# A change to a kernel

A Trainium2 kernel in raw Bass. Each change is traced through the code before it is run; then its result is given, and at the end why.

## The inputs

From the reference program:

~~~python
kernel_name = 'mk_adaln_ffn_d4_seqx_r8_746b77'
~~~

The reference program's inputs, by name, type and shape:

~~~text
x: float32 [64, 32, 512]
itok_B_8_3872: int32 [64]
itok_B_1_14: int32 [64]
itok_B_0_7: int32 [64]
itok_B_9_3973: int32 [64]
L0_cond_log_dt: float32 [32]
L0_cond_C: float32 [32, 64, 2]
L0_cond_log_A_real: float32 [32, 64]
L0_cond_A_imag: float32 [32, 64]
L0_cond_D: float32 [32]
L0_ffn_weight_fp8: float8_e4m3fn [512, 512]
L0_ffn_weight_scale: float32 [1]
L1_cond_weight: float32 [16, 512, 512]
L1_ffn_w1: float32 [1376, 512]
L1_ffn_w2: float32 [1376, 512]
L1_ffn_w3: float32 [512, 1376]
L2_cond_W: float32 [512, 512]
L2_cond_Wr: float32 [8, 512]
L2_cond_A: float32 [8, 16, 512]
L2_cond_B: float32 [8, 512, 16]
L2_ffn_Wq: float32 [64, 512]
L2_ffn_Wr: float32 [48, 64]
L2_ffn_aux_keys: float32 [128, 64]
L2_ffn_aux_values: float32 [128, 512]
L2_ffn_Wvd: float32 [32, 512]
L2_ffn_Wvu: float32 [512, 32]
L2_ffn_Wu1: float32 [128, 512]
L2_ffn_bu1: float32 [128]
L2_ffn_Wu2: float32 [1, 128]
L2_ffn_bu2: float32 [1]
L2_ffn_gate_w1: float32 []
L2_ffn_gate_bias: float32 []
L2_ffn_log_rel: float32 [128]
L3_cond_conv_w: float32 [1, 1, 5]
L3_ffn_W: float32 [512, 512]
L3_ffn_b: float32 [512]
L3_ffn_A: float32 [512, 32]
L3_ffn_Bmat: float32 [32, 512]
L3_ffn_LiMEs: float32 [8, 32]
~~~

## The kernel

This version passes the check below. Parts that the changes do not touch are left out, as marked.

~~~python
import numpy as np
import concourse.bass as bass
from concourse import mybir
from contextlib import ExitStack
f32 = mybir.dt.float32
f16 = mybir.dt.float16
bf16 = mybir.dt.bfloat16
i32 = mybir.dt.int32
u8 = mybir.dt.uint8
u16 = mybir.dt.uint16
ALU = mybir.AluOpType
ACT = mybir.ActivationFunctionType
AX = mybir.AxisListType
P = 128
NB, S, D = 64, 32, 512
TOK = NB * S
DC = D // P
TB = 4
TW = TOK // TB
NT = TW // P
TT = TOK // P
MODES = 64
LA, LC = 16, 32
PAD = P
KROW = PAD + D
GH = 2
HG = S // GH
ADAPT = 16
GB = 4
GX = 8
NGR = (NB + ADAPT * (GB - 1)) // GB
HID = 1376
HCH = [min(P, HID - P * c) for c in range((HID + P - 1) // P)]
NH = len(HCH)
E, R = 8, 16
BOT, RDIM, NSLOT, VB = 64, 48, 128, 32
RANK = 32
BLK = 64
HALF = 1408
SENT = 6
CMULT = LC + LA
ANCH = TOK // 2
# ... lines 43 to 46 left out
BOUNDS = ((NF4[:-1] + NF4[1:]) * np.float32(0.5)).astype(np.float32)
STEPS = (NF4[1:] - NF4[:-1]).astype(np.float32)
STEEP = 2.0 ** 40
ROUND = float(1.5 * 2 ** 23)
# ... lines 51 to 53 left out
TWO_PI = 2 * np.pi
PI_A = float(np.float32(6.28125))
PI_B = float(np.float32(np.round((TWO_PI - 6.28125) * 2 ** 21) / 2 ** 21))
PI_C = float(np.float32(TWO_PI - 6.28125 - PI_B))
C_ID = 0
C_MUL = C_ID + P
C_IOTA = C_MUL + CMULT
C_L = C_IOTA + P
C_PCOL = C_L + DC
C_BND = C_PCOL + 1
C_COLS = C_BND + len(BOUNDS)
def constants():
    c = np.zeros((P, C_COLS), np.float32)
    c[:, C_ID:C_ID + P] = np.eye(P)
    c[:, C_MUL:C_MUL + CMULT] = np.concatenate([np.arange(LC), LC * np.arange(LA)])
    c[:, C_IOTA:C_IOTA + P] = np.arange(P)
    p = np.arange(P)[:, None]
    c[:, C_L:C_L + DC] = np.arange(DC) * P + p
    c[:, C_PCOL] = np.arange(P)
    c[:, C_BND:] = -BOUNDS * np.float32(STEEP)
    diag = (np.arange(NB)[:, None] == (np.arange(TOK) // S)[None, :]).astype(np.float32)
    return c, diag
def build(nc, A, out):
    ctx = ExitStack()
    with ctx:
        def sb(name, shape, dt=f32):
            return ctx.enter_context(nc.sbuf_tensor(name, shape, dt))
        ps = ctx.enter_context(nc.psum_tensor("ps", [P, 8, 512], f32))
        kpad = nc.dram_tensor("kpad", [S, KROW], f32, kind="Internal")
        xkeep = nc.dram_tensor("xkeep", [P, DC, TOK], f32, kind="Internal")
        X = sb("X", [P, DC, TOK])
        Yp = sb("Yp", [P, DC * TOK + GB * S])
        Up = sb("Up", [P, DC, TOK + (GB - 1) * S])
        yf = Yp[:, 0:DC * TOK]
        Y = yf.rearrange("p (c n) -> p c n", c=DC)
        uf = Up[:, :, :].rearrange("p c n -> p (c n)")
        uc = uf[:, 0:DC * TOK].rearrange("p (c n) -> p c n", c=DC)
        T = sb("T", [P, 2, GH, D])
# ... lines 92 to 96 left out
        def chunk(wf, c):
            return wf[:, c * DC * P:c * DC * P + DC * HCH[c]].rearrange("p (k h) -> p k h", k=DC)
# ... lines 99 to 108 left out
        NTR = LC + 2 * LA
# ... lines 110 to 122 left out
        NS = len(strips)
# ... lines 124 to 143 left out
        NWS, WSINC = 3, [16, 32, 16]
        WS = [[w3f[:, o + c * D:o + (c + 1) * D] for c in range(k)] for o, k in ((DC * D, DC), (2 * DC * D, DC - 1), (0, DC))]
        WS[1].append(w1f[:, (NH - 3) * DC * P:(NH - 2) * DC * P])
        NG = 4
        gslot = ps[:, 0:NG, :].rearrange("p b (c n) -> p b c n", c=DC)
        l2w = w2f[:, 0:2048].rearrange("p (c o) -> p c o", c=DC)
        rawf = raw[:, :, :].rearrange("p a b -> p (a b)")
# ... lines 151 to 153 left out
        l2b = tail[:, 1024:1536]
        l2q = tail[:, 1536:1792].rearrange("p (c o) -> p c o", c=DC)
        wvd = tail[:, 1920:2048].rearrange("p (c o) -> p c o", c=DC)
        avT = acc[:, 0:512].rearrange("p (c o) -> p c o", c=DC)
        wvu = acc[0:VB, 512:1024]
        v1 = acc[0:VB, 1024:1024 + NSLOT]
        bm2 = rawf[0:2 * RANK, 2048:2560]
        l2r = sb("l2r", [P, DC, E])
        rq48 = sb("rq48", [BOT, RDIM])
        kk = sb("kk", [BOT + 1, 2 * NSLOT])
        akT = kk[:, NSLOT:]
        bu1 = sb("bu1", [P, 1])
        wu2 = sb("wu2", [P, 1])
        gsc = sb("gsc", [P, 3])
        lan_i = sb("lan_i", [P, TT], i32)
        lan = sb("lan", [P, TT])
        lbias = sb("lbias", [P, TT, E])
        b3 = sb("b3", [P, DC])
        b8 = sb("b8", [P, E])
        lim = sb("lim", [E, RANK])
        limT = sb("limT", [RANK, E])
        lim2 = sb("lim2", [E, 2 * RANK])
        cw = sb("cw", [P, 5])
        lc_i = sb("lc_i", [P, 1], i32)
        ilen = sb("ilen", [P, 2])
        sg = [yf[:, (DC * TOK // TW - 2 + i) * TW:(DC * TOK // TW - 1 + i) * TW] for i in range(2)]
        in_y = [yf[:, i * TW:(i + 1) * TW] for i in range(DC * TOK // TW - 2)]
        in_x = [X[:, i // TB, i % TB * TW:(i % TB + 1) * TW] for i in range(DC * TB)]
        in_t = [tf[:, i * TW:(i + 1) * TW] for i in range(4)]
        UPS = [(tb, c) for pair in range(0, TB, 2) for c in range(NH) for tb in (pair, pair + 1)]
        DOWNS = [(tb, c) for tb in range(TB) for c in range(NH)]
        in_u = [Up[:, i % DC, i // DC * TW:(i // DC + 1) * TW] for i in range(2 * DC)]
        RING = len(in_y) + len(in_x) + len(in_t) + len(in_u)
        T_FIRST = RING - len(in_t)
        slots, kept_x, after = {}, [], {}
# ... lines 189 to 205 left out
        X_FIRST = min(UPS.index(n) for n in kept_x)
        X_LAST = max(DOWNS.index(n) for n in kept_x)
        free = [0]
        def cut(n, parts=P):
            a = free[0]
            free[0] += n
            assert free[0] <= DC * TOK
            return uf[0:parts, a:a + n]
        def tiles(n, k, parts=P):
            return cut(n * k, parts).rearrange("p (t k) -> p t k", t=n)
# ... lines 216 to 230 left out
        PR = w1f[:, 0:TT * NSLOT].rearrange("p (t k) -> p t k", t=TT)
        PT = w1f[:, 2048:4096]
        SL, ZA, YM = 0, RANK, 2 * RANK
# ... lines 234 to 236 left out
        zt = w2f[0:YM, 0:TOK]
# ... lines 238 to 244 left out
        wT = w3f[0:E, 2048:3072]
        ysm = w3f[hi64, 3072:3072 + 4 * 40].rearrange("p (a b) -> p a b", a=4)
        l3w = w3f[:, 3584:5632].rearrange("p (c o) -> p c o", c=DC)
        yd = yf[hi64, 0:TOK]
        G = yf[:, TOK:2 * TOK]
        tmp = [yf[:, 2 * TOK + i * TW:2 * TOK + (i + 1) * TW] for i in range(2)]
        zp = [yf[0:YM, 2 * TOK + (2 + i) * TW:2 * TOK + (3 + i) * TW] for i in range(2)]
        results = [region[:, i * TW:(i + 1) * TW] for region, k in
                   ((w1f, 4), (tf, 4), (rawf, 4), (yf[:, 3 * TOK + 2 * TW:], 2), (vf, 2)) for i in range(k)]
        zg = yf[0:2 * E, 3 * TOK:3 * TOK + TOK // 2]
        var = sb("var", [P, TT, 2])
        lv = sb("lv", [P, TT])
        lvs = sb("lvs", [P, 2])
        lrn = sb("lrn", [P, TT])
        den = sb("den", [P, TT])
        gq = sb("gq", [P, 6, TT])
        s = {}
        for n in """g_xs d_nrm m_ready m_used g_nrm d_xs p_w16 a_rk a_v2 p_rke a_kk g_pad d_wz p_va a_va p_lgt a_lgt l_l3 a_w16 d_w16 d_ak d_rmx a_fo g_x2 l_cst l_s4 l_s5 l_w0 l_u l_x l_len l_ids l_kpa l_kpb l_keep l_back l_strip0 l_strip1 l_strip2 l_strip3 l_strip4 l_raw0 l_raw1 l_wa0 l_wa1 l_wa2 l_late l_prep l_l3w
                l_sml l_diag l_bm l_out d_sl
                v_step d_ones d_zp0 d_ang a_ang d_pp p_k d_k d_w0 p_conv d_conv p_ffn0 d_x1
                d_oneh p_ord d_ord p_ad ad_out  d_dq p_qt a_qt p_gu a_silu d_h p_down d_x2
                p_prep a_v1 p_v2 p_lg d_gl a_ge d_gate p_ha a_ha p_gx d_hg p_c2 a_c2 g_xc
                p_tr d_st p_q a_q p_gup a_gu p_lr a_lr p_sc d_am a_pr a_lv p_lv a_sg d_un a_gt
                d_pn p_pt a_pt p_aux d_x3 p_za a_zt d_yd d_ys a_yg d_gex p_gb a_g d_zg p_sl d_mx g_mx d_lg3 a_e3 d_th a_mk
                d_w3 p_wt a_wt p_pm d_zp p_o d_o""".split():
            s[n] = ctx.enter_context(nc.semaphore(n))
        block = ctx.enter_context(nc.Block())
        UNITS = [(1, c) for c in range(NH)] + [(3, q) for q in range(4)]
        NU = len(UNITS)
        LEV = len(BOUNDS)
        PARTS = LEV * NU
        NCV, NF0, NAD = 10, 28, 57
        UP_A = 17
        BANKS0 = [4, 5, 0, 1, 2, 3]
        BANKS_AUX = [6, 7, 4, 5]
        BANKS3 = [4, 5, 6, 7, 2, 3]
        QB = np.cumsum([0] + [2 if k == 1 else (NH + 3) // 4 for k, _ in UNITS]).tolist()
        K_CONV = [min(max(g - 4, 0), NCV) for g in range(HG)]
        K_FFN0 = [NCV + min(2 * (n + 1), NF0) for n in range(TB * DC)]
        AD_LAST = K_FFN0[-1] + NAD
        K_AD = [K_FFN0[-1] + (a + 1) * NAD // ADAPT for a in range(ADAPT)]
        W12 = LEV * NH
        K_UP = [AD_LAST - (-(W12 - AD_LAST) * (n + 1) // UP_A) if n < UP_A else
# ... lines 288 to 290 left out
        def normed(eng, u):
            if u == 0:
                eng.wait_ge(s["g_nrm"], 1)
            else:
                eng.wait_ge(s["d_nrm"], u)
        QBANK = [6 + i % 2 if i < QB[2] else 4 + i % 4 for i in range(QB[NU])]
        def free_bank(i):
            return max([j + 1 for j in range(i) if QBANK[j] == QBANK[i]], default=0)
        def parts_of(K, i, first=0):
            return range(K[i - 1] if i else first, K[i])
        def units_between(a, b):
            return [u for u in range(NU) if a < LEV * (u + 1) <= b]
        def turns_ffn0(n):
            return units_between(K_FFN0[n - 3] if n >= 3 else 0, K_FFN0[n - 2]) if n >= 2 else []
        def turns_ad(a):
            if a == 0:
                return []
            return units_between(K_AD[a - 2] if a >= 2 else K_FFN0[-1], K_AD[a - 1]) + (
                units_between(K_AD[a - 1], K_AD[a]) if a == ADAPT - 1 else [])
        def turns_up(n):
            late = [u for u in units_between(AD_LAST, PARTS)]
            at = {u: min(next(i for i in range(RING) if K_UP[i] >= LEV * (u + 1)) + (1 if u == NU - 2 else 2), RING - 1)
                  for u in late}
            return [u for u in late if at[u] == n]
        def unit_shape(u):
            return (HCH[UNITS[u][1]], 2 * D) if UNITS[u][0] == 1 else (P, HALF)
        def acc_of(u):
            return acc if u % 2 == 0 else tf if u >= 3 else acc_early
        def banks_before(u):
            return QB[u - 1] if u >= 2 else 0
# ... lines 321 to 341 left out
        def down_bank(tb):
            return 4 - 4 * (tb % 2)
        def tok(tb):
            return slice(tb * TW, (tb + 1) * TW)
        def tile(tb, t):
            return slice(tb * TW + t * P, tb * TW + (t + 1) * P)
        @block.sync
        def _(sp):
# ... lines 350 to 407 left out
            def keep(tb):
                sp.wait_ge(s["d_x1"], (tb + 1) * DC)
                sp.dma_start(xkeep.ap()[:, :, tok(tb)], X[:, :, tok(tb)]).then_inc(s["l_keep"], 16)
            def load_adapter(a):
                w = a % NWS
                if w == 1:
                    sp.dma_start(w3f[:, 2 * DC * D:2 * DC * D + (DC - 1) * D].rearrange("p (c o) -> p c o", c=DC - 1),
                                 A["wa"][a][0:(DC - 1) * P, :].rearrange("(c p) o -> p c o", p=P)).then_inc(s["l_wa1"], 16)
                    sp.dma_start(WS[1][DC - 1], A["wa"][a][(DC - 1) * P:, :]).then_inc(s["l_wa1"], 16)
                else:
                    o = DC * D if w == 0 else 0
                    sp.dma_start(w3f[:, o:o + DC * D].rearrange("p (c o) -> p c o", c=DC),
                                 A["wa"][a].rearrange("(c p) o -> p c o", p=P)).then_inc(s[f"l_wa{w}"], 16)
# ... lines 421 to 443 left out
            for u in units_between(K_AD[-4], PARTS):
                if u + 2 < NU:
                    load_unit(u + 2)
            sp.wait_ge(s["m_ready"], 15 * NU)
            for dst, name in ((l2a, "l2a"), (l2u, "wu1"), (l2q, "wq"), (wvd, "wvd")):
                sp.dma_start(dst, A[name].rearrange("(c p) o -> p c o", p=P)).then_inc(s["l_late"], 16)
            sp.dma_start(l2b, A["l2b"]).then_inc(s["l_late"], 16)
            sp.wait_ge(s["p_qt"], QB[NU])
            sp.wait_ge(s["p_gu"], TB * NH)
            sp.dma_start(l2w, A["l2w"].rearrange("(c p) o -> p c o", p=P)).then_inc(s["l_late"], 16)
            sp.dma_start(avT, A["avT"].rearrange("(c p) o -> p c o", p=P)).then_inc(s["l_prep"], 16)
            sp.dma_start(wvu, A["wvu"]).then_inc(s["l_prep"], 16)
            sp.wait_ge(s["p_down"], X_LAST + 1)
            sp.wait_ge(s["l_keep"], 16 * TB)
            for tb in range(TB):
                sp.dma_start(X[:, :, tok(tb)], xkeep.ap()[:, :, tok(tb)]).then_inc(s["l_back"], 16)
            sp.dma_start(aT, A["l3aT"]).then_inc(s["l_l3"], 16)
            sp.dma_start(wz[:, :, ZA:YM], A["l3a"].rearrange("(c p) o -> p c o", p=P)).then_inc(s["l_l3"], 16)
            sp.dma_start(diag, A["diag"]).then_inc(s["l_diag"], 16)
            sp.dma_start(bm2[RANK:, :], A["bmat"]).then_inc(s["l_bm"], 16)
            sp.wait_ge(s["p_down"], TB * NH)
            sp.dma_start(l3w, A["l3w"].rearrange("(c p) o -> p c o", p=P)).then_inc(s["l_l3w"], 16)
            for n in range(TB * DC):
                tb, oc = n // DC, n % DC
                sp.wait_ge(s["d_o"], n + 1)
                sp.dma_start(out[oc * P:(oc + 1) * P, tok(tb)], results[n]).then_inc(s["l_out"], 16)
            sp.wait_ge(s["l_out"], 16 * TB * DC)
        @block.gpsimd
        def _(pool):
            pool.dma_start(idc_i[:, :], A["ids"].rearrange("(n a) -> n a", a=1)).then_inc(s["l_ids"], 16)
            pool.dma_start(idr_i[:, :], A["ids"].partition_broadcast(NB)).then_inc(s["l_ids"], 16)
            for dst, src in ((l2r[:, :, :], A["wr"].rearrange("(c p) o -> p c o", p=P)), (rq48[:, :], A["wrq"]),
                             (akT[0:BOT, :], A["akT"]),
                             (akT[BOT:BOT + 1, :], A["log_rel"].partition_broadcast(1)),
                             (kk[BOT:BOT + 1, 0:NSLOT], A["log_rel"].partition_broadcast(1)),
                             (bu1[:, :], A["bu1"].rearrange("(n a) -> n a", a=1)), (wu2[:, :], A["wu2"]),
                             (gsc[:, 0:1], A["gate_w1"].partition_broadcast(P)),
                             (gsc[:, 1:2], A["gate_bias"].partition_broadcast(P)),
                             (gsc[:, 2:3], A["bu2"].partition_broadcast(P)),
                             (b3[:, :], A["b3"]), (b8[:, :], A["b3row"][0:E].partition_broadcast(P)),
                             (lim[:, :], A["lim"]), (limT[:, :], A["limT"]),
                             (cw[hi64, :], A["conv_w"].partition_broadcast(NB)),
                             (lc_i[hi64, :], A["len3"].rearrange("(n a) -> n a", a=1))):
                pool.dma_start(dst, src).then_inc(s["l_sml"], 16)
            for q in range(4):
                src = A["lang"][q]
                pool.dma_start(lan_i[q * S:(q + 1) * S, :], src.partition_broadcast(S)).then_inc(s["l_sml"], 16)
            h, w = unit_shape(0)
            pool.wait_ge(s["d_rmx"], 1)
            r = raw[0:h, 0, 0:w].rearrange("p (n k) -> p n k", k=BLK)
            nc.gpsimd.tensor_tensor(r, r, rmax[0:h, 0:w // BLK].unsqueeze(2).to_broadcast([h, w // BLK, BLK]),
                                    ALU.mult).then_inc(s["g_nrm"], 1)
            pool.wait_ge(s["d_ord"], 1)
            first = [pool.value_load(order[0:1, GX + i:GX + i + 1], min_val=0, max_val=NB - 1) for i in range(8)]
            pool.wait_ge(s["d_x1"], TB * DC)
            pool.sem_inc(s["g_xs"], GX - GB + 1)
            for i, b in enumerate(first):
                pool.tensor_copy(Y[:, :, (GX + i) * S:(GX + i + 1) * S], X[:, :, bass.ds(b * S, S)]).then_inc(s["g_xs"], 1)
            with pool.Fori(GX // 4 + 2, NB // 4) as t:
                bs = [pool.value_load(order[0:1, bass.ds(t * 4 + i, 1)], min_val=0, max_val=NB - 1) for i in range(4)]
                for i, b in enumerate(bs):
                    pool.tensor_copy(Y[:, :, bass.ds(t * (4 * S) + i * S, S)], X[:, :, bass.ds(b * S, S)]).then_inc(s["g_xs"], 1)
            nc.gpsimd.memset(Yp[:, DC * TOK:], 0.0).then_inc(s["g_xs"], GB)
            pool.wait_ge(s["l_back"], 16 * TB)
            for tb in range(TB - 2):
                pool.wait_ge(s["a_fo"], tb + 1)
                with pool.Fori(0, TW // S // 4) as t:
                    bs = [pool.value_load(order[0:1, bass.ds(t * 4 + (tb * (TW // S) + i), 1)], min_val=0, max_val=NB - 1)
                          for i in range(4)]
                    for i, b in enumerate(bs):
                        pool.tensor_tensor(X[:, :, bass.ds(b * S, S)], X[:, :, bass.ds(b * S, S)],
                                           fo[tb][:, :, bass.ds(t * (4 * S) + i * S, S)], ALU.add
                                           ).then_inc(s["g_x2"], 1)
            pool.wait_ge(s["p_down"], TB * NH)
            nc.gpsimd.memset(wz[:, :, 2 * E:ZA], 0.0).then_inc(s["g_pad"], 1)
            nc.gpsimd.memset(bm2[0:RANK, :], 0.0).then_inc(s["g_pad"], 1)
            nc.gpsimd.memset(w3f[0:YM, 0:TOK], 0.0).then_inc(s["g_pad"], 1)
            for tb in range(TB):
                pool.wait_ge(s["a_c2"], tb + 1)
                pool.wait_ge(s["p_c2"], tb + 1)
                nc.gpsimd.tensor_tensor(X[:, :, tok(tb)], X[:, :, tok(tb)], Y[:, :, tok(tb)], ALU.add
                                        ).then_inc(s["g_xc"], 1)
            pool.wait_ge(s["d_mx"], 1)
            nc.gpsimd.partition_all_reduce(gm2, mx2, P, bass.bass_isa.ReduceOp.absmax).then_inc(s["g_mx"], 1)
        NSML = 16 * 20
        @block.scalar
        def _(act):
# ... lines 531 to 538 left out
            def level(m):
                u, i = divmod(m, LEV)
                h, w = unit_shape(u)
                normed(act, u)
                if m >= 2:
                    act.wait_ge(s["m_used"], m - 1)
                nc.scalar.activation(above[0:h, m % 2, 0:w], raw[0:h, u % 2, 0:w], ACT.Relu,
                                     scale=STEEP, bias=cst[0:h, C_BND + i:C_BND + i + 1]).then_inc(s["m_ready"], 1)
            def evac_quant(u):
                for m, pairs in enumerate(quant_dests(u)):
                    act.wait_ge(s["p_qt"], QB[u] + m + 1)
                    for dst, src in pairs:
                        last = nc.scalar.activation(dst, src, ACT.Copy)
                    last.then_inc(s["a_qt"], 1)
# ... lines 553 to 573 left out
            def layer1_out(tb):
                act.wait_ge(s["p_down"], (tb + 1) * NH)
                b0 = down_bank(tb)
                nc.scalar.activation(fo[tb], ps[:, b0:b0 + 4, :], ACT.Copy).then_inc(s["a_fo"], 1)
# ... lines 578 to 606 left out
            def gates(tb):
                act.wait_ge(s["p_lgt"], tb + 1)
                if tb:
                    act.wait_ge(s["p_lg"], tb)
                nc.scalar.activation(lgT, ps[0:E, 1, :], ACT.Copy).then_inc(s["a_lgt"], 1)
                act.wait_ge(s["p_ha"], tb + 1)
                if tb:
                    act.wait_ge(s["d_hg"], tb)
                nc.scalar.activation(ha, ps[:, 0, :], ACT.Copy).then_inc(s["a_ha"], 1)
                act.wait_ge(s["d_gl"], tb + 1)
                nc.scalar.activation(ge, ge, ACT.Exp).then_inc(s["a_ge"], 1)
# ... lines 618 to 646 left out
            def turned(tb):
                act.wait_ge(s["p_pt"], tb + 1)
                nc.scalar.activation(PT[:, tok(tb)], ps[:, 4 + tb % 2, :], ACT.Copy).then_inc(s["a_pt"], 1)
            def slices(tb):
                act.wait_ge(s["p_za"], tb + 1)
                nc.scalar.activation(zt[:, tok(tb)], ps[0:YM, tb, :], ACT.Copy).then_inc(s["a_zt"], 1)
# ... lines 653 to 671 left out
        def _(pe):
            def mm(o, l, r, start, stop, **kw):
                return nc.tensor.matmul(o, l, r, start=start, stop=stop, **kw)
# ... lines 675 to 757 left out
            def up(n):
                tb, c = UPS[n]
                h = HCH[c]
                if tb == 0:
                    pe.wait_ge(s["a_qt"], QB[c + 1])
                if n >= 2:
                    pe.wait_ge(s["d_h"], n - 1)
                for wf, bk in ((w1f, n % 2), (w2f, 2 + n % 2)):
                    for k in range(DC):
                        last = mm(ps[0:h, bk, :], chunk(wf, c)[:, k, :], Up[:, k, tok(tb)], k == 0, k == DC - 1)
                last.then_inc(s["p_gu"], 1)
            def down(n):
                tb, c = DOWNS[n]
                h = HCH[c]
                pe.wait_ge(s["d_h"], UPS.index((tb, c)) + 1)
                if c == 0 and tb >= 2:
                    pe.wait_ge(s["a_fo"], tb - 1)
                if c == 0 and tb == 1:
                    pe.wait_ge(s["d_h"], TB * NH)
                for oc in range(DC):
                    last = mm(ps[:, down_bank(tb) + oc, :], W3T[0:h, c, oc * P:(oc + 1) * P], slots[tb, c][0:h, :], c == 0, c == NH - 1)
                last.then_inc(s["p_down"], 1)
            def prepare():
# ... lines 781 to 797 left out
                last.then_inc(s["p_v2"], 1)
                pe.wait_ge(s["a_rk"], 2)
                mm(ps[0:BOT, 4, 256:256 + NSLOT], wrn, rk, True, True).then_inc(s["p_rke"], 1)
            for n in range(RING):
                up(n)
# ... lines 803 to 812 left out
            pe.wait_ge(s["d_x2"], NB // 2)
            pe.wait_ge(s["g_x2"], NB // 2)
            pe.wait_ge(s["a_kk"], 1)
            pe.wait_ge(s["a_w16"], 1)
            pe.wait_ge(s["a_v2"], 2)
            def gates(tb):
                if tb >= 2:
                    pe.wait_ge(s["a_q"], tb - 1)
                for c in range(DC):
                    last = mm(ps[0:E, 1, :], l2r[:, c, :], X[:, c, tok(tb)], c == 0, c == DC - 1)
                last.then_inc(s["p_lgt"], 1)
                for c in range(DC):
                    last = mm(ps[:, 0, :], l2a[:, c, :], X[:, c, tok(tb)], c == 0, c == DC - 1)
                last.then_inc(s["p_ha"], 1)
                pe.wait_ge(s["a_lgt"], tb + 1)
                for t in range(NT):
                    last = nc.tensor.transpose(ps[:, 2, t * E:(t + 1) * E], lgT[:, t * P:(t + 1) * P], ident[0:E, 0:E])
                last.then_inc(s["p_lg"], 1)
            gates(0)
            for tb in range(TB):
# ... lines 833 to 838 left out
                        if oc == 2:
                            pe.wait_ge(s["d_am"], tb)
                    for c in range(DC):
                        mm(ps[:, 4 + oc, :], l2w[:, c, oc * P:(oc + 1) * P], X[:, c, tok(tb)], c == 0, False)
                if tb == 0:
                    pe.wait_ge(s["d_wz"], 2)
                    pe.wait_ge(s["g_pad"], 3)
                    for c in range(DC):
                        last = mm(ps[:, 3, 0:P], v2T[:, c, :], wz[:, c, :], c == 0, c == DC - 1)
                    last.then_inc(s["p_va"], 1)
                pe.wait_ge(s["d_gate"], tb + 1)
                if tb:
                    pe.wait_ge(s["d_st"], NT * tb)
# ... lines 852 to 870 left out
                for t in range(NT):
                    if tb or t >= 2:
                        pe.wait_ge(s["d_st"], NT * tb + t - 1)
                    else:
                        pe.wait_ge(s["a_va"], 1)
                    if t == 1 and tb + 1 < TB:
                        pe.wait_ge(s["d_gl"], tb + 2)
# ... lines 878 to 880 left out
                pe.wait_ge(s["a_q"], tb + 1)
                pe.wait_ge(s["d_ak"], 1)
                for t in range(NT):
                    last = mm(ps[:, 6 + t // 2, t % 2 * 2 * NSLOT:(t % 2 + 1) * 2 * NSLOT], qT[:, t * P:(t + 1) * P],
# ... lines 885 to 890 left out
            def slices(tb):
                if tb == 0:
                    pe.wait_ge(s["a_q"], TB)
                if tb == 2:
                    pe.wait_ge(s["d_st"], TT)
                pe.wait_ge(s["g_xc"], tb + 1)
                for c in range(DC):
                    mm(ps[:, tb, :], wz[:, c, :], X[:, c, tok(tb)], c == 0, False)
            def slices_aux(tb):
                pe.wait_ge(s["a_pt"], tb + 1)
                mm(ps[:, tb, :], va, PT[:, tok(tb)], False, True).then_inc(s["p_za"], 1)
            def turn_probs(tb):
                pe.wait_ge(s["d_pn"], tb + 1)
                if tb >= 2:
                    pe.wait_ge(s["a_pt"], tb - 1)
                for t in range(NT):
                    last = nc.tensor.transpose(ps[:, 4 + tb % 2, t * P:(t + 1) * P], PR[:, tb * NT + t, :], ident)
                last.then_inc(s["p_pt"], 1)
# ... lines 909 to 911 left out
            pe.wait_ge(s["a_lr"], TB)
            mm(ps[:, 5, 8:9], ones[:, :], lvs[:, 0:1], True, True).then_inc(s["p_lv"], 1)
            slices(2)
            slices(3)
# ... lines 916 to 920 left out
            for n in range(TB * DC):
                tb, oc = n // DC, n % DC
                if n >= 4:
                    pe.wait_ge(s["d_x3"], n - 3)
                mm(ps[:, BANKS_AUX[n % 4], :], v2[:, oc * P:(oc + 1) * P], PT[:, tok(tb)], True, True).then_inc(s["p_aux"], 1)
            pe.wait_ge(s["l_l3w"], 16)
            def base(n):
                tb, oc = n // DC, n % DC
                if n < 4:
                    pe.wait_ge(s["d_x3"], TB * DC - 4 + BANKS_AUX.index(BANKS3[n]) + 1)
                elif n < 6:
                    pe.wait_ge(s["a_zt"], n - 1)
                    pe.wait_ge(s["d_yd"], n - 1)
                else:
                    pe.wait_ge(s["d_o"], n - 5)
                for c in range(DC):
                    mm(ps[:, BANKS3[n % 6], :], l3w[:, c, oc * P:(oc + 1) * P], X[:, c, tok(tb)], c == 0, False)
            def spread_gate(tb):
                pe.wait_ge(s["d_gex"], tb + 1)
                if tb >= 2:
                    pe.wait_ge(s["a_g"], tb - 1)
                else:
                    pe.wait_ge(s["a_zt"], tb + 1)
                    pe.wait_ge(s["d_yd"], tb + 1)
                mm(ps[:, tb % 2, :], ones[:, :], gex[tb], True, True).then_inc(s["p_gb"], 1)
            def ranks(tb):
                if tb == 0:
                    pe.wait_ge(s["a_wt"], 2)
                if tb >= 2:
                    pe.wait_ge(s["d_zp"], tb - 1)
                mm(ps[0:YM, tb % 2, 0:256], lim2[:, :], wT[:, tb * 256:(tb + 1) * 256], True, True).then_inc(s["p_pm"], 1)
            def lift(n):
                tb, oc = n // DC, n % DC
                pe.wait_ge(s["d_zp"], tb + 1)
                mm(ps[:, BANKS3[n % 6], :], bm2[:, oc * P:(oc + 1) * P], zp[tb % 2], False, True).then_inc(s["p_o"], 1)
            for tb in range(TB):
                spread_gate(tb)
            base(0)
            base(1)
            base(2)
            pe.wait_ge(s["d_zg"], 1)
# ... lines 962 to 968 left out
            base(5)
            pe.wait_ge(s["d_w3"], 1)
            for k in range(2):
                for t in range(4):
                    last = nc.tensor.transpose(ps[0:E, k, t * P:(t + 1) * P], tm3[:, 4 * k + t, :], ident)
                last.then_inc(s["p_wt"], 1)
            ranks(0)
            ranks(1)
            pe.wait_ge(s["l_bm"], 16)
            for n in range(TB * DC):
                if n % DC == 0 and n and n // DC + 1 < TB:
                    ranks(n // DC + 1)
                lift(n)
                if n < 10 and n % 2:
                    base(6 + n // 2)
                elif n >= 10 and n + 1 < TB * DC:
                    base(n + 1)
        @block.vector
        def _(dve):
            V = nc.vector
            count = [0]
            def link(ins):
                count[0] += 1
                ins.then_inc(s["v_step"], 1)
                dve.wait_ge(s["v_step"], count[0])
            def tt(o, a, b, op):
                link(V.tensor_tensor(o, a, b, op))
            def ts(o, a, x, y, op0, op1):
                link(V.tensor_scalar(o, a, x, y, op0, op1))
            def stt(o, a, x, b, op0, op1):
                link(V.scalar_tensor_tensor(out=o, in0=a, scalar=x, in1=b, op0=op0, op1=op1))
            V.memset(ones[:, :], 1.0).then_inc(s["d_ones"], 1)
            V.memset(zpad, 0.0).then_inc(s["d_zp0"], 1)
            dve.wait_ge(s["l_s4"], 80)
            sl_ = [sm[:, i, :] for i in range(32)]
            ldt, lar, aim, cre, cim = sl_[0:5]
# ... lines 1005 to 1059 left out
            def cmul(xr, xi, ar, ai, br, bi):
                tt(t1, ar, br, ALU.mult)
                tt(t2, ai, bi, ALU.mult)
                tt(xr, t1, t2, ALU.subtract)
                tt(t1, ar, bi, ALU.mult)
                tt(t2, ai, br, ALU.mult)
                tt(xi, t1, t2, ALU.add)
# ... lines 1067 to 1141 left out
            def conv_out(g):
                dve.wait_ge(s["p_conv"], g + 1)
                V.tensor_tensor(Y.rearrange("p c (b s) -> p c s b", s=S)[:, :, g * GH:(g + 1) * GH, :],
                                ps[:, g % 6, :].rearrange("p (c k b) -> p c k b", c=DC, k=GH),
                                mnat[:, :, :].unsqueeze(2).to_broadcast([P, DC, GH, NB]), ALU.mult
                                ).then_inc(s["d_conv"], 1)
# ... lines 1148 to 1176 left out
            V.tensor_copy(order[:, NB:], gord[:, :]).then_inc(s["d_ord"], 1)
            dve.wait_ge(s["l_len"], 32)
            link(V.tensor_copy(lenf[:, :, :], leni[:, :, :]))
            for c in range(DC):
                link(V.tensor_scalar(mnat[:, c, :], lenf[:, 0, :], cst[:, C_L + c:C_L + c + 1], None, ALU.is_gt))
            for g in range(HG):
                for k in parts_of(K_CONV, g):
                    level(k)
                conv_out(g)
            dve.wait_ge(s["l_x"], 16)
            for n in range(TB * DC):
                tb, oc = n // DC, n % DC
# ... lines 1189 to 1193 left out
                V.scalar_tensor_tensor(out=X[:, oc, tok(tb)], in0=ps[:, BANKS0[n % len(BANKS0)], :], scalar=wsc[:, 0:1],
                                       in1=X[:, oc, tok(tb)], op0=ALU.mult, op1=ALU.add).then_inc(s["d_x1"], 1)
            dve.wait_ge(s["d_x1"], TB * DC)
            for i, b in enumerate(first):
                dve.tensor_copy(Y[:, :, i * S:(i + 1) * S], X[:, :, bass.ds(b * S, S)]).then_inc(s["d_xs"], 1)
            dve.wait_ge(s["d_conv"], HG)
            for c in range(DC):
# ... lines 1201 to 1205 left out
            link(V.tensor_copy(lan[:, :], lan_i[:, :]))
            tt(lbias[:, :, :], cst[:, C_IOTA:C_IOTA + E].unsqueeze(1).to_broadcast([P, TT, E]),
               lan[:, :].unsqueeze(2).to_broadcast([P, TT, E]), ALU.is_equal)
            ts(lbias[:, :, :], lbias[:, :, :], 5.0, None, ALU.mult, ALU.bypass)
            link(V.tensor_copy(ilen[hi64, 0:1], lc_i[hi64, :]))
            link(V.reciprocal(ilen[hi64, 1:2], ilen[hi64, 0:1]))
            link(V.memset(lim2[:, 0:RANK], 0.0))
            link(V.tensor_copy(lim2[:, RANK:], lim[:, :]))
            def hidden(n):
                h = HCH[UPS[n][1]]
                dve.wait_ge(s["a_silu"], n + 1)
                if n >= RING:
                    dve.wait_ge(s["p_down"], after[n] + 1)
                if n == T_FIRST:
                    dve.wait_ge(s["p_qt"], QB[NU - 1])
                if n == X_FIRST:
                    dve.wait_ge(s["l_keep"], 16 * TB)
                    dve.wait_ge(s["g_xs"], NB - GB + 1)
                V.tensor_tensor(slots[UPS[n]][0:h, :], sg[n % 2][0:h, :], ps[0:h, 2 + n % 2, :], ALU.mult
                                ).then_inc(s["d_h"], 1)
# ... lines 1226 to 1229 left out
            for n in range(RING, TB * NH):
                hidden(n)
            dve.wait_ge(s["l_back"], 16 * TB)
            n0 = (TB - 2) * (TW // S)
            dve.wait_ge(s["a_fo"], TB - 1)
            with dve.Fori(n0, n0 + TW // S, 4) as t:
                bs = [dve.value_load(order[0:1, bass.ds(t + i, 1)], min_val=0, max_val=NB - 1) for i in range(4)]
# ... lines 1237 to 1243 left out
            for i, b in enumerate(last):
                dve.tensor_tensor(X[:, :, bass.ds(b * S, S)], X[:, :, bass.ds(b * S, S)],
                                  ps[:, b0:b0 + 4, i * S:(i + 1) * S], ALU.add).then_inc(s["d_x2"], 1)
            dve.wait_ge(s["g_x2"], NB // 2)
            dve.wait_ge(s["d_x2"], NB // 2)
            for i in range(SENT):
# ... lines 1250 to 1252 left out
            dve.wait_ge(s["p_prep"], 1)
            V.tensor_scalar(akT[0:BOT, :], akT[0:BOT, :], float(BOT ** -0.5), None, ALU.mult).then_inc(s["d_ak"], 1)
            def gates(tb):
                dve.wait_ge(s["p_lg"], tb + 1)
# ... lines 1257 to 1275 left out
            V.tensor_copy(wz[:, :, YM:], mnat[:, :, :]).then_inc(s["d_wz"], 1)
            dve.wait_ge(s["l_l3w"], 16)
            V.tensor_copy(wz[:, :, 0:E], l3w[:, :, 0:E]).then_inc(s["d_wz"], 1)
# ... lines 1279 to 1328 left out
            def add_aux(tb):
                for oc in range(DC):
                    n = tb * DC + oc
                    dve.wait_ge(s["p_aux"], n + 1)
                    V.tensor_tensor(X[:, oc, tok(tb)], X[:, oc, tok(tb)], ps[:, BANKS_AUX[n % 4], :], ALU.add
                                    ).then_inc(s["d_x3"], 1)
# ... lines 1335 to 1345 left out
            V.scalar_tensor_tensor(out=ysm[:, 1, 0:S], in0=ysm[:, 0, 4:4 + S], scalar=cw[hi64, 4:5], in1=ysm[:, 1, 0:S],
                                   op0=ALU.mult, op1=ALU.add).then_inc(s["d_ys"], 1)
            add_aux(1)
            dve.wait_ge(s["a_yg"], 1)
            for tb in range(TB):
                V.tensor_tensor(gex[tb][hi64, :].rearrange("p (b s) -> p b s", s=S),
                                diag[:, tok(tb)].rearrange("p (b s) -> p b s", s=S),
                                ysm[:, 2:3, 0:S].to_broadcast([NB, TW // S, S]), ALU.mult).then_inc(s["d_gex"], 1)
            add_aux(2)
            add_aux(3)
            dve.wait_ge(s["a_zt"], TB)
            dve.wait_ge(s["a_g"], TB)
            V.tensor_tensor(zg, zt[0:2 * E, 1::2], G[0:2 * E, 1::2], ALU.mult).then_inc(s["d_zg"], 1)
            dve.wait_ge(s["p_sl"], 1)
            src = ps[:, 0, 0:8 * 2 * E].rearrange("p (t k) -> p t k", t=8)
# ... lines 1361 to 1378 left out
            for t in range(8):
                link(V.max(tp3[:, t, :], pr3[:, t, :]))
            V.tensor_tensor(mk3, pr3, tp3[:, :, 1:2].to_broadcast([P, 8, E]), ALU.subtract).then_inc(s["d_th"], 1)
            dve.wait_ge(s["a_mk"], 1)
            tt(tm3, pr3, mk3, ALU.mult)
            link(V.tensor_reduce(ss3[:, 3, :], tm3, AX.X, ALU.add))
            ts(ss3[:, 3, :], ss3[:, 3, :], 1e-9, None, ALU.add, ALU.bypass)
            link(V.reciprocal(ss3[:, 4, :], ss3[:, 3, :]))
            V.tensor_tensor(tm3, tm3, ss3[:, 4, :].unsqueeze(2).to_broadcast([P, 8, E]), ALU.mult).then_inc(s["d_w3"], 1)
            def ranks(tb):
                dve.wait_ge(s["p_pm"], tb + 1)
                if tb >= 2:
                    dve.wait_ge(s["p_o"], (tb - 1) * DC)
                V.scalar_tensor_tensor(out=zp[tb % 2].rearrange("p (a k) -> p a k", k=2),
                                       in0=ps[0:YM, tb % 2, 0:256].unsqueeze(2).to_broadcast([YM, 256, 2]), scalar=0.5,
                                       in1=zt[:, tok(tb)].rearrange("p (a k) -> p a k", k=2),
                                       op0=ALU.mult, op1=ALU.mult).then_inc(s["d_zp"], 1)
            ranks(0)
            ranks(1)
            for n in range(TB * DC):
                tb, oc = n // DC, n % DC
                if oc == 0 and tb and tb + 1 < TB:
                    ranks(tb + 1)
                dve.wait_ge(s["p_o"], n + 1)
                tt(tmp[n % 2], ps[:, BANKS3[n % 6], :], G[:, tok(tb)], ALU.mult)
                V.scalar_tensor_tensor(out=results[n], in0=tmp[n % 2], scalar=b3[:, oc:oc + 1],
                                       in1=X[:, oc, tok(tb)], op0=ALU.add, op1=ALU.add).then_inc(s["d_o"], 1)
def kernel(**inputs):
    import numpy as _np
    import concourse.bacc as _bacc
    from concourse import mybir as _mybir
    from concourse.bass_utils import run_bass_kernel_spmd as _run
    g = {k: _np.asarray(v) for k, v in inputs.items()}
    x = g["x"]
    const, diag = constants()
    lay = {
        "const": const, "diag": diag,
        "xconv": x.transpose(2, 1, 0).reshape(DC, P, S * NB)[:, ::-1],
        "xT": x.reshape(TOK, D).T,
        "log_A_real": g["L0_cond_log_A_real"].T, "A_imag": g["L0_cond_A_imag"].T,
        "C_re": g["L0_cond_C"][..., 0].T, "C_im": g["L0_cond_C"][..., 1].T,
        "log_dt": g["L0_cond_log_dt"], "Dskip": g["L0_cond_D"],
        "len0": g["itok_B_8_3872"], "len3": g["itok_B_9_3973"], "ids": g["itok_B_1_14"], "lang": g["itok_B_0_7"].reshape(TT, 4).T,
        "w0": g["L0_ffn_weight_fp8"].T, "w0scale": g["L0_ffn_weight_scale"],
        "wa": g["L1_cond_weight"].transpose(0, 2, 1),
        "w1": g["L1_ffn_w1"], "w2": g["L1_ffn_w2"], "w3": g["L1_ffn_w3"].reshape(D // 2, 2 * HID),
        "l2w": g["L2_cond_W"].T, "wr": g["L2_cond_Wr"].T, "l2a": g["L2_cond_A"].reshape(E * R, D).T,
        "l2b": g["L2_cond_B"].transpose(0, 2, 1).reshape(E * R, D),
        "wq": g["L2_ffn_Wq"].T, "wrq": g["L2_ffn_Wr"].T, "akT": g["L2_ffn_aux_keys"].T,
        "avT": g["L2_ffn_aux_values"].T, "wvd": g["L2_ffn_Wvd"].T, "wvu": g["L2_ffn_Wvu"].T,
        "wu1": g["L2_ffn_Wu1"].T, "bu1": g["L2_ffn_bu1"], "wu2": g["L2_ffn_Wu2"].T, "bu2": g["L2_ffn_bu2"],
        "gate_w1": g["L2_ffn_gate_w1"].reshape(1), "gate_bias": g["L2_ffn_gate_bias"].reshape(1),
        "log_rel": g["L2_ffn_log_rel"],
        "conv_w": g["L3_cond_conv_w"].reshape(5),
        "l3w": g["L3_ffn_W"].T, "b3": g["L3_ffn_b"].reshape(DC, P).T, "b3row": g["L3_ffn_b"],
        "l3a": g["L3_ffn_A"], "l3aT": g["L3_ffn_A"].T, "bmat": g["L3_ffn_Bmat"],
        "lim": g["L3_ffn_LiMEs"], "limT": g["L3_ffn_LiMEs"].T,
    }
    nc = _bacc.Bacc("TRN2", target_bir_lowering=False, num_devices=1)
    arrays, A = {}, {}
    for name, a in lay.items():
        a = _np.ascontiguousarray(a)
        arrays[f"in_{name}"] = a
        A[name] = nc.dram_tensor(f"in_{name}", a.shape, _mybir.dt.from_np(a.dtype), kind="ExternalInput").ap()
    out = nc.dram_tensor("out_T", (D, TOK), f32, kind="ExternalOutput").ap()
    build(nc, A, out)
    r = _run(nc, [arrays], core_ids=[0])
    return _np.ascontiguousarray(r.results[0]["out_T"].T).reshape(NB, S, D)
~~~

## The check

Each version is built for the chip and then run in the instruction-level simulator with its race detector on. The run must end, and the outputs must be finite and agree with the reference within bounds. A version can fail by a data race, a semaphore race, a deadlock, NaN or inf, wrong values, a read of memory that it has not written, or a refusal by the build. The simulator fills memory that was never written with NaN and refuses most reads of bytes that still belong to an earlier tile.

## Change 1, to the kernel above

~~~diff
--- before.py
+++ after.py
@@ -157,7 +157,7 @@
         avT = acc[:, 0:512].rearrange("p (c o) -> p c o", c=DC)
         wvu = acc[0:VB, 512:1024]
         v1 = acc[0:VB, 1024:1024 + NSLOT]
-        bm2 = rawf[0:2 * RANK, 2048:2560]
+        bm4 = rawf[:, 2048:2048 + P]
         l2r = sb("l2r", [P, DC, E])
         rq48 = sb("rq48", [BOT, RDIM])
         kk = sb("kk", [BOT + 1, 2 * NSLOT])
@@ -172,7 +172,7 @@
         b8 = sb("b8", [P, E])
         lim = sb("lim", [E, RANK])
         limT = sb("limT", [RANK, E])
-        lim2 = sb("lim2", [E, 2 * RANK])
+        lim4 = sb("lim4", [E, DC * RANK])
         cw = sb("cw", [P, 5])
         lc_i = sb("lc_i", [P, 1], i32)
         ilen = sb("ilen", [P, 2])
@@ -248,7 +248,7 @@
         yd = yf[hi64, 0:TOK]
         G = yf[:, TOK:2 * TOK]
         tmp = [yf[:, 2 * TOK + i * TW:2 * TOK + (i + 1) * TW] for i in range(2)]
-        zp = [yf[0:YM, 2 * TOK + (2 + i) * TW:2 * TOK + (3 + i) * TW] for i in range(2)]
+        zq = yf[:, 0:TOK]
         results = [region[:, i * TW:(i + 1) * TW] for region, k in
                    ((w1f, 4), (tf, 4), (rawf, 4), (yf[:, 3 * TOK + 2 * TW:], 2), (vf, 2)) for i in range(k)]
         zg = yf[0:2 * E, 3 * TOK:3 * TOK + TOK // 2]
@@ -259,7 +259,7 @@
         den = sb("den", [P, TT])
         gq = sb("gq", [P, 6, TT])
         s = {}
-        for n in """g_xs d_nrm m_ready m_used g_nrm d_xs p_w16 a_rk a_v2 p_rke a_kk g_pad d_wz p_va a_va p_lgt a_lgt l_l3 a_w16 d_w16 d_ak d_rmx a_fo g_x2 l_cst l_s4 l_s5 l_w0 l_u l_x l_len l_ids l_kpa l_kpb l_keep l_back l_strip0 l_strip1 l_strip2 l_strip3 l_strip4 l_raw0 l_raw1 l_wa0 l_wa1 l_wa2 l_late l_prep l_l3w
+        for n in """l_zq g_xs d_nrm m_ready m_used g_nrm d_xs p_w16 a_rk a_v2 p_rke a_kk g_pad d_wz p_va a_va p_lgt a_lgt l_l3 a_w16 d_w16 d_ak d_rmx a_fo g_x2 l_cst l_s4 l_s5 l_w0 l_u l_x l_len l_ids l_kpa l_kpb l_keep l_back l_strip0 l_strip1 l_strip2 l_strip3 l_strip4 l_raw0 l_raw1 l_wa0 l_wa1 l_wa2 l_late l_prep l_l3w
                 l_sml l_diag l_bm l_out d_sl
                 v_step d_ones d_zp0 d_ang a_ang d_pp p_k d_k d_w0 p_conv d_conv p_ffn0 d_x1
                 d_oneh p_ord d_ord p_ad ad_out  d_dq p_qt a_qt p_gu a_silu d_h p_down d_x2
@@ -277,7 +277,7 @@
         UP_A = 17
         BANKS0 = [4, 5, 0, 1, 2, 3]
         BANKS_AUX = [6, 7, 4, 5]
-        BANKS3 = [4, 5, 6, 7, 2, 3]
+        BANKS3 = [4, 5, 6, 7, 2, 3, 0, 1]
         QB = np.cumsum([0] + [2 if k == 1 else (NH + 3) // 4 for k, _ in UNITS]).tolist()
         K_CONV = [min(max(g - 4, 0), NCV) for g in range(HG)]
         K_FFN0 = [NCV + min(2 * (n + 1), NF0) for n in range(TB * DC)]
@@ -460,9 +460,14 @@
             sp.dma_start(aT, A["l3aT"]).then_inc(s["l_l3"], 16)
             sp.dma_start(wz[:, :, ZA:YM], A["l3a"].rearrange("(c p) o -> p c o", p=P)).then_inc(s["l_l3"], 16)
             sp.dma_start(diag, A["diag"]).then_inc(s["l_diag"], 16)
-            sp.dma_start(bm2[RANK:, :], A["bmat"]).then_inc(s["l_bm"], 16)
+            for oc in range(DC):
+                sp.dma_start(bm4[oc * RANK:(oc + 1) * RANK, :], A["bmat"][:, oc * P:(oc + 1) * P]).then_inc(s["l_bm"], 16)
             sp.wait_ge(s["p_down"], TB * NH)
             sp.dma_start(l3w, A["l3w"].rearrange("(c p) o -> p c o", p=P)).then_inc(s["l_l3w"], 16)
+            sp.wait_ge(s["a_zt"], TB)
+            sp.wait_ge(s["d_ys"], 1)
+            for oc in range(DC):
+                sp.dma_start(zq[oc * RANK:(oc + 1) * RANK, :], zt[ZA:YM, :]).then_inc(s["l_zq"], 16)
             for n in range(TB * DC):
                 tb, oc = n // DC, n % DC
                 sp.wait_ge(s["d_o"], n + 1)
@@ -516,7 +521,6 @@
                                            ).then_inc(s["g_x2"], 1)
             pool.wait_ge(s["p_down"], TB * NH)
             nc.gpsimd.memset(wz[:, :, 2 * E:ZA], 0.0).then_inc(s["g_pad"], 1)
-            nc.gpsimd.memset(bm2[0:RANK, :], 0.0).then_inc(s["g_pad"], 1)
             nc.gpsimd.memset(w3f[0:YM, 0:TOK], 0.0).then_inc(s["g_pad"], 1)
             for tb in range(TB):
                 pool.wait_ge(s["a_c2"], tb + 1)
@@ -842,7 +846,7 @@
                         mm(ps[:, 4 + oc, :], l2w[:, c, oc * P:(oc + 1) * P], X[:, c, tok(tb)], c == 0, False)
                 if tb == 0:
                     pe.wait_ge(s["d_wz"], 2)
-                    pe.wait_ge(s["g_pad"], 3)
+                    pe.wait_ge(s["g_pad"], 2)
                     for c in range(DC):
                         last = mm(ps[:, 3, 0:P], v2T[:, c, :], wz[:, c, :], c == 0, c == DC - 1)
                     last.then_inc(s["p_va"], 1)
@@ -931,10 +935,12 @@
                 elif n < 6:
                     pe.wait_ge(s["a_zt"], n - 1)
                     pe.wait_ge(s["d_yd"], n - 1)
+                elif n < 8:
+                    pe.wait_ge(s["d_zp"], TB)
                 else:
-                    pe.wait_ge(s["d_o"], n - 5)
+                    pe.wait_ge(s["d_o"], n - 7)
                 for c in range(DC):
-                    mm(ps[:, BANKS3[n % 6], :], l3w[:, c, oc * P:(oc + 1) * P], X[:, c, tok(tb)], c == 0, False)
+                    mm(ps[:, BANKS3[n % 8], :], l3w[:, c, oc * P:(oc + 1) * P], X[:, c, tok(tb)], c == 0, False)
             def spread_gate(tb):
                 pe.wait_ge(s["d_gex"], tb + 1)
                 if tb >= 2:
@@ -946,13 +952,13 @@
             def ranks(tb):
                 if tb == 0:
                     pe.wait_ge(s["a_wt"], 2)
-                if tb >= 2:
-                    pe.wait_ge(s["d_zp"], tb - 1)
-                mm(ps[0:YM, tb % 2, 0:256], lim2[:, :], wT[:, tb * 256:(tb + 1) * 256], True, True).then_inc(s["p_pm"], 1)
+                mm(ps[:, tb % 2, tb // 2 * 256:tb // 2 * 256 + 256], lim4[:, :], wT[:, tb * 256:(tb + 1) * 256], True, True
+                   ).then_inc(s["p_pm"], 1)
             def lift(n):
                 tb, oc = n // DC, n % DC
                 pe.wait_ge(s["d_zp"], tb + 1)
-                mm(ps[:, BANKS3[n % 6], :], bm2[:, oc * P:(oc + 1) * P], zp[tb % 2], False, True).then_inc(s["p_o"], 1)
+                g = slice(oc * RANK, (oc + 1) * RANK)
+                mm(ps[:, BANKS3[n % 8], :], bm4[g, :], zq[g, tok(tb)], False, True).then_inc(s["p_o"], 1)
             for tb in range(TB):
                 spread_gate(tb)
             base(0)
@@ -972,17 +978,16 @@
                 for t in range(4):
                     last = nc.tensor.transpose(ps[0:E, k, t * P:(t + 1) * P], tm3[:, 4 * k + t, :], ident)
                 last.then_inc(s["p_wt"], 1)
-            ranks(0)
-            ranks(1)
-            pe.wait_ge(s["l_bm"], 16)
-            for n in range(TB * DC):
-                if n % DC == 0 and n and n // DC + 1 < TB:
-                    ranks(n // DC + 1)
-                lift(n)
-                if n < 10 and n % 2:
-                    base(6 + n // 2)
-                elif n >= 10 and n + 1 < TB * DC:
-                    base(n + 1)
+            for tb in range(TB):
+                ranks(tb)
+            pe.wait_ge(s["l_bm"], 16 * DC)
+            last_base = 5
+            for group in ([0, 1, 2, 3], [4, 5, 6, 7], [8, 9, 10, 11], [12, 13], [14], [15]):
+                while last_base < group[-1]:
+                    last_base += 1
+                    base(last_base)
+                for n in group:
+                    lift(n)
         @block.vector
         def _(dve):
             V = nc.vector
@@ -1209,8 +1214,7 @@
             ts(lbias[:, :, :], lbias[:, :, :], 5.0, None, ALU.mult, ALU.bypass)
             link(V.tensor_copy(ilen[hi64, 0:1], lc_i[hi64, :]))
             link(V.reciprocal(ilen[hi64, 1:2], ilen[hi64, 0:1]))
-            link(V.memset(lim2[:, 0:RANK], 0.0))
-            link(V.tensor_copy(lim2[:, RANK:], lim[:, :]))
+            link(V.tensor_copy(lim4[:, :].rearrange("p (a r) -> p a r", a=DC), lim[:, :].unsqueeze(1).to_broadcast([E, DC, RANK])))
             def hidden(n):
                 h = HCH[UPS[n][1]]
                 dve.wait_ge(s["a_silu"], n + 1)
@@ -1385,22 +1389,16 @@
             ts(ss3[:, 3, :], ss3[:, 3, :], 1e-9, None, ALU.add, ALU.bypass)
             link(V.reciprocal(ss3[:, 4, :], ss3[:, 3, :]))
             V.tensor_tensor(tm3, tm3, ss3[:, 4, :].unsqueeze(2).to_broadcast([P, 8, E]), ALU.mult).then_inc(s["d_w3"], 1)
-            def ranks(tb):
+            dve.wait_ge(s["l_zq"], 16 * DC)
+            for tb in range(TB):
                 dve.wait_ge(s["p_pm"], tb + 1)
-                if tb >= 2:
-                    dve.wait_ge(s["p_o"], (tb - 1) * DC)
-                V.scalar_tensor_tensor(out=zp[tb % 2].rearrange("p (a k) -> p a k", k=2),
-                                       in0=ps[0:YM, tb % 2, 0:256].unsqueeze(2).to_broadcast([YM, 256, 2]), scalar=0.5,
-                                       in1=zt[:, tok(tb)].rearrange("p (a k) -> p a k", k=2),
-                                       op0=ALU.mult, op1=ALU.mult).then_inc(s["d_zp"], 1)
-            ranks(0)
-            ranks(1)
+                zv = zq[:, tok(tb)].rearrange("p (a k) -> p a k", k=2)
+                V.scalar_tensor_tensor(out=zv, in0=ps[:, tb % 2, tb // 2 * 256:tb // 2 * 256 + 256].unsqueeze(2).to_broadcast(
+                    [P, 256, 2]), scalar=0.5, in1=zv, op0=ALU.mult, op1=ALU.mult).then_inc(s["d_zp"], 1)
             for n in range(TB * DC):
                 tb, oc = n // DC, n % DC
-                if oc == 0 and tb and tb + 1 < TB:
-                    ranks(tb + 1)
                 dve.wait_ge(s["p_o"], n + 1)
-                tt(tmp[n % 2], ps[:, BANKS3[n % 6], :], G[:, tok(tb)], ALU.mult)
+                tt(tmp[n % 2], ps[:, BANKS3[n % 8], :], G[:, tok(tb)], ALU.mult)
                 V.scalar_tensor_tensor(out=results[n], in0=tmp[n % 2], scalar=b3[:, oc:oc + 1],
                                        in1=X[:, oc, tok(tb)], op0=ALU.add, op1=ALU.add).then_inc(s["d_o"], 1)
 def kernel(**inputs):
~~~

### Trace

1. The hunks in order.
- `bm2` (rows 0:64, 512 columns of `rawf`) becomes `bm4 = rawf[:, 2048:2048 + P]`.
- `lim2` [8, 64] becomes `lim4` [8, 128], 256 more bytes per partition.
- `zp` (two slots in `yf`) becomes `zq = yf[:, 0:TOK]`.
- Semaphore `l_zq` is new, and `BANKS3` grows to eight with banks 0 and 1.
- SP loads `bm4` with four DMAs. After `a_zt` and `d_ys` it copies `zt[ZA:YM, :]` into four partition groups of `zq`.
- Pool loses one memset, and the `g_pad` wait drops from 3 to 2.
- PE `base`, `ranks`, `lift` and their issue order change.
- DVE fills `lim4`, then scales all of `zq` in place before the output loop, which reads modulo 8 banks.

2. Does `bm4` hold the right bytes? For `oc` = 0, rows 0:32 get `bmat` columns 0:128; for `oc` = 3, rows 96:128 get columns 384:512. The lift uses `bm4[g, :]` with `g` = 0:32 up to 96:128, so each slice is written under that name. Four increments of 16 meet `pe.wait_ge(s["l_bm"], 16 * DC)` = 64, the full total. The output results in `rawf` use columns 0:2048 and end where `bm4` starts. Rows 64:128 of columns 2048:2176 are newly taken; the definitions that could place another tensor there are left out, so no fault can be shown.

3. Do the counts survive the removed memset? Pool now raises `g_pad` twice, for `wz` and for `w3f[0:YM, 0:TOK]`; the printed PE wait is 2. The zero rows of `bm2` were needed only for a K of 64. The new K is 32 and no zero rows are read. This closes.

4. `lim4` is written by one linked DVE copy, `lim` broadcast over four groups of 32. The matmul with `lim4` as stationary operand has K = 8 and M = 128, giving each group of 32 output partitions the same 32 ranks. Its moving operand is `wT`, 8 rows by 256 columns. The shapes agree, and 256 fp32 columns fit a bank.

5. Who last uses `yf[:, 0:TOK]` before the DMAs into `zq`? It is chunk 0 of `Y`, later `yd` on the upper rows.
- Pool reads `Y` and raises `g_xc`; `slices(tb)` waits for `g_xc`, then `p_za` leads to `a_zt`. SP waits `a_zt` 4, so those reads are over.
- The statement that raises `d_ys` follows the convolution on `ysm`. Part of the reduction of `yd` is left out; its result feeds `ysm` before `d_ys`, and SP waits for `d_ys`.
- `G` starts at column 2048, `tmp` at 4096, and the `yf` results at 7168. None overlaps `zq`.
The source `zt[32:64]` is complete at `a_zt` 4, and no printed output region lies in `w2f`.

6. Is `l_zq` safe, and can SP block? Total 64, one wait for 64, in DVE. SP has already issued `l3w`, `diag` and `bmat` by then, and `a_zt` and `d_ys` need no later SP load. The output DMAs come after and wait for `d_o`. There is no cycle here. DVE then updates `zv` in place with identical input and output patterns; one tensor input is PSUM, one SBUF, which is legal.

7. Bank rotation, by hand.
- Bases 0 to 5 take banks 4, 5, 6, 7, 2, 3 as before. Bases 6 and 7 take banks 0 and 1 after `d_zp` 4, so all reads of the rank products are done.
- Base 8 (bank 4) waits `d_o` 1, which follows the linked read of output 0. Base 11 waits `d_o` 4; base 15 waits `d_o` 8.
- Groups run lifts 0..3, then bases 6, 7 and lifts 4..7, then bases 8..11 and lifts 8..11. Next come bases 12, 13 with their lifts, then 14, then 15. Base 11 needs only output 3, whose lift was issued in the first group. No deadlock.
- Each lift adds with `start` False after its own base, and no other `start` falls in that bank between. The `ranks` starts hit banks 0 and 1, where no base is open.

8. Lifts of different `oc` start at rows 0, 32, 64, 96, so they are different row tiles. Lifts 0..3 write banks 4, 5, 6, 7, and 4..7 write 2, 3, 0, 1: no bank is shared inside a group. Each lift does share its bank with its full-height base; the Trainium skill's measured row-tile collision, in its PSUM page, is for tiles of one tiling mode, so that is not shown to apply.

9. The rank products. PE runs `for tb in range(TB): ranks(tb)` and the wait `if tb >= 2: pe.wait_ge(s["d_zp"], tb - 1)` is gone. Destinations: tb 0 is bank 0 columns 0:256; tb 1 is bank 1 columns 0:256; tb 2 is bank 0 columns 256:512; tb 3 is bank 1 columns 256:512. DVE waits `p_pm` ≥ 1 for tb 0 and reads bank 0 columns 0:256, all 128 partitions, each column twice. Is `ranks(2)` ordered against that read? PE waits only for `a_wt` 2 at tb 0; the next PE wait on `d_zp` comes in the lifts. DVE waits for `p_pm` 1, not 3. Neither direction is ordered. The same holds for tb 1 against `ranks(3)` in bank 1.

10. Do disjoint columns excuse it? The data survive: `start=True` in `ranks(2)` clears bits over the bank, not the bytes of columns 0:256, so DVE's values would be right by bytes. But the Trainium skill's page "PSUM — Partial Sum Buffer" says that a TensorE write and a VectorE access in the same bank and quadrant collide even at disjoint columns, raise an error and can return wrong data, and asks for guards by bank. The timing overlaps naturally. After `ranks(0)` completes, DVE streams 512 elements at 0.96 GHz, over 500 ns, while PE has only `ranks(1)` before `ranks(2)`. The DVE wait on `l_zq` may already be met, since the gating arithmetic lies between. The concurrent readers of `ps[:, tb, :]` elsewhere are split at row 64, in different quadrants; here both sides span all four.

11. Weighing. The `bm4` rows, the `zq` reuse, the counts and the bank rotation hold on the printed lines. The one fault found is step 9: PE writes the other half of banks 0 and 1 while DVE may still read the first half, with the ordering wait removed. It is a bank conflict, not a byte overlap, so a check by bytes alone would let the version through with correct values. The forecast is a race on those PSUM banks, held with moderate confidence.

Verdict before the run: it fails with a data race (chance of passing: 42 in 100).

### Result

The version failed with a data race.

~~~text
PsumBankConflict: PSUM bank conflict (core 0): DVE READ(ps) and the earlier PE WRITE(ps) both use PSUM bank 0, partitions 0-31, and nothing orders them: the earlier instruction is PE instruction #1630 and engine DVE is only synchronized with PE instructions through #1628.
Prior Instruction I-6282 :  PE Matmult out=[dt.float32@ps_set+256:[[4096, 128], [1, 256]]] in=[dt.float32@W3T_set+2560:[[5632, 8], [1, 256]], dt.float32@lim4_set:[[128, 8], [1, 128]]] start_tensor_calc=True stop_tensor_calc=True tile_size=(32, 128) tile_position=(0, 0)  update:S[p_pm]++1
Current Instruction I-8705 : DVE TensorScalarPtr wait:S[p_pm]>=1 out=[dt.float32@Yp_set:[[8320, 128], [1, 512]]] in=[dt.float32@ps_set:[[4096, 128], [1, 256], [0, 2]], 0.5, dt.float32@Yp_set:[[8320, 128], [1, 512]]] op0=AluOpType.mult reverse0=False op1=AluOpType.mult reverse1=False apply_transpose=False is_tensor_scalar_addr=False is_scalar_tensor_tensor=True is_tensor_tensor_scan=False negate_second_output=False  update:S[d_zp]++1
Prior Instruction Traceback:
  File 
~~~

## Trying a fix

Step 9 found it: PE #1630 is `ranks(2)` (`ps_set+256`, `W3T_set+2560`). DVE's `S[p_pm]>=1` covers only #1628, `ranks(0)`. The deleted `d_zp` wait must return: it orders `ranks(2)` and `ranks(3)` after the reads of banks 0 and 1.

~~~diff
--- before.py
+++ after.py
@@ -953,4 +953,6 @@
                 if tb == 0:
                     pe.wait_ge(s["a_wt"], 2)
+                if tb >= 2:
+                    pe.wait_ge(s["d_zp"], tb - 1)
                 mm(ps[:, tb % 2, tb // 2 * 256:tb // 2 * 256 + 256], lim4[:, :], wT[:, tb * 256:(tb + 1) * 256], True, True
                    ).then_inc(s["p_pm"], 1)
~~~

`ranks(2)` waits for `d_zp` 1 and `ranks(3)` for 2, so each write follows the read of its bank. DVE needs only `p_pm` 1 and 2 and `l_zq` to raise those counts, and none depends on the held matmuls, so no cycle forms. The later lift waits are unchanged. Remaining risks are the row-tiled lifts sharing banks with full-height bases, and an unprinted user of the new rows of `bm4`. Chance of passing: 85 in 100.

The patched version passed the check.

The run confirms that the two `d_zp` waits order the reuse of banks 0 and 1; the patched version was not run on a chip. The patch cures the fault at both banks. It gives up issuing the four `ranks` without a DVE wait. "The deleted `d_zp` wait must return" is too strong: DVE waiting for all four `p_pm` counts before its first read would also order the pairs. The risk named for `bm4` rests on left-out lines.

## Why change 1 failed

The deciding rule is in the Trainium skill's page "PSUM — Partial Sum Buffer": TensorE and VectorE may not use one bank and quadrant together, even at disjoint columns. Before the change the `d_zp` wait held `ranks(2)` and `ranks(3)` until DVE's earlier read of the bank was done. By that page a chip is exposed too: an overlap raises `PSUM_COLLISION`, and colliding reads mostly return wrong data (not run).

The trace in hindsight. Step 9 decided it, and step 10 supplied the bank rule for disjoint columns. The patched version keeps the `bm4`, `zq` and `l_zq` lines, the eight-bank rotation and the regrouped lifts, so for the simulator the questions about those in steps 2, 5, 6 and 7 are settled. Step 2 and the `yd` part of step 5 rested on left-out lines. Step 8 stays open for a chip: each lift and its base share a bank with different row extents, and a simulator pass decides nothing there.

To carry over. When a wait between two engines that share a PSUM bank is removed, check that every access by one engine is ordered against every access by the other in the same bank and quadrant, reads against reads included, whichever columns they touch. Here that means both column halves of the bank, not only the half being read.
